# A change to a kernel

A Trainium2 kernel in raw Bass. Each change is traced through the code before it is run; then its result is given, and at the end why.

## The inputs

The reference program's inputs, by name, type and shape:

~~~text
L0_attn_x: float32 [4, 512, 128]
L0_attn_Wq: float32 [128, 128]
L0_attn_bq: float32 [128]
L0_attn_Wk: float32 [128, 128]
L0_attn_bk: float32 [128]
L0_attn_Wv: float32 [128, 128]
L0_attn_bv: float32 [128]
L0_attn_Wl: float32 [128, 128]
L0_attn_bl: float32 [128]
L0_attn_Wo: float32 [128, 128]
L0_attn_bo: float32 [128]
L0_ffn_W_r: float32 [128, 128]
L0_ffn_W_k: float32 [128, 128]
L0_ffn_W_v: float32 [128, 128]
L0_ffn_mu_r: float32 [128]
L0_ffn_mu_k: float32 [128]
~~~

## The kernel

This version passes the check below. Parts that the changes do not touch are left out, as marked.

~~~python
import concourse.bass as bass
from concourse import mybir
from contextlib import ExitStack
def sandwich_kernel(nc, x, Wq, bq, Wk, bk, Wv, bv, Wl, bl, Wo, bo, W_r, W_k, W_v, mu_r, mu_k, out):
    fp32 = mybir.dt.float32
    bf16 = mybir.dt.bfloat16
    u32 = mybir.dt.uint32
    ALU = mybir.AluOpType
    ACT = mybir.ActivationFunctionType
    AX = mybir.AxisListType
    ds = bass.ds
    NB, T, E = x.shape
    H = 16
    D = E // H
    P = 128
    NT = T // P
    GH = 4
    NG = H // GH
    BLK = NG * NT
    LEAD = 6
    PARTS = 3
    ROWS = PARTS * PARTS * D
    KEXP = ROWS + PARTS
    PAD = 64
    QUAD = 32
    SCALE = float(D) ** -0.5
    EPS = 1e-5
    MINUS_ONES = 0xBF80BF80
    ctx = ExitStack()
    with ctx:
        def sb(name, shape, dt=fp32):
            return ctx.enter_context(nc.sbuf_tensor(name, shape, dt))
        def pb(name, shape, dt=fp32):
            return ctx.enter_context(nc.psum_tensor(name, shape, dt))
        def sem(name):
            return ctx.enter_context(nc.semaphore(name))
        q_scr = nc.dram_tensor("q_scr", [NB, PARTS, D, H, T], bf16, kind="Internal").ap()
        k_scr = nc.dram_tensor("k_scr", [NB, D, PARTS, H, T], bf16, kind="Internal").ap()
# ... lines 39 to 41 left out
        WQ, WK, WV, WL, WO, WR, WKF, WVF = range(8)
        w_T = sb("w_T", [P, 5, E])
        T_WK, T_WV, T_WR, T_WKF, T_WVF = range(5)
        w_kl = sb("w_kl", [P, 2, E])
        vec = sb("vec", [P, 8])
        V_BQ, V_BK, V_BV, V_BL, V_MR, V_MK = range(6)
# ... lines 48 to 73 left out
        QS = [sb(f"QS{g}", [P, GH, T], bf16) for g in range(NG)]
        KS = [sb(f"KS{g}", [P, GH, T], bf16) for g in range(NG)]
# ... lines 76 to 78 left out
        MC = GH * NT
# ... lines 80 to 153 left out
        q_rdy = sem("q_rdy")
        q_tak = sem("q_tak")
        q_r1 = sem("q_r1")
        q_p1 = sem("q_p1")
        q_p2 = sem("q_p2")
        k_rdy = sem("k_rdy")
        k_tak = sem("k_tak")
        k_r1 = sem("k_r1")
        k_p1 = sem("k_p1")
        k_p2 = sem("k_p2")
        v_rdy = sem("v_rdy")
        v_tak = sem("v_tak")
        q_wr = [sem(f"q_wr{b}") for b in range(NB)]
        k_wr = [sem(f"k_wr{b}") for b in range(NB)]
        ld = [sem(f"ld{g}") for g in range(NG)]
        LW = 1 + PARTS
        vg_rdy = sem("vg_rdy")
        a_rdy = sem("a_rdy")
        a_max = sem("a_max")
        m_p0 = sem("m_p0")
        m_r1 = sem("m_r1")
        m_p1 = sem("m_p1")
        m_p2 = sem("m_p2")
        m_rdy = sem("m_rdy")
        m_tak = sem("m_tak")
        m_in = sem("m_in")
        b_rdy = sem("b_rdy")
        e_rdy = sem("e_rdy")
        pv_done = sem("pv_done")
        o_tak = sem("o_tak")
        on_rdy = sem("on_rdy")
# ... lines 185 to 225 left out
        HALF = NT // 2
# ... lines 227 to 263 left out
        def z_cols(u):
            return slice(HALF * P * u, HALF * P * (u + 1))
        def z_tiles(u):
            return range(HALF * u, HALF * (u + 1))
        JOBS = [("F", "on-1", on_tak, NG, 0), ("M", "m1", m_tak, NG, 2), ("F", "oT", oT_tak, 1, 0),
# ... lines 269 to 272 left out
        PE_AT = {"on-1": (2, 1), "m1": (2, 4), "oT": (3, 0), "y": (3, 3), "on0": (5, 1), "m2": (6, 2),
                 "x1T": (8, 4), "on1": (9, 1), "m3": (10, 3), "r": (10, 4), "kf": (11, 3),
                 "f": (13, 0), "m4": (14, 3), "on2": (15, 0)}
        ACT_AT = {"o-1": (1, 1), "m1": (3, 0), "oT": (3, 1), "o0": (5, 0), "m2": (7, 0), "x1T": (9, 0),
                  "o1": (9, 0), "m3": (10, 1), "r": (11, 0), "kf": (12, 0), "o2": (13, 0),
                  "m4": (15, 0)}
        DVE_AT = {"on-1": (2, 0), "y": (3, 1), "y_stats0": (3, 1), "y_stats1": (3, 1), "on0": (5, 1),
# ... lines 280 to 283 left out
        def job_before(b, job, first, last):
            have = [j for j in JOBS if not (first and j[0] == "F") and not (last and j[0] == "L")]
            at = [j[1] for j in have].index(job)
            if not at:
                return (m_tak, 1) if first else (on_tak, b * NG - 1)
            _, _, taken, a, c = have[at - 1]
            return taken, b * a + c
        def later(n):
            return not isinstance(n, int) or n > 0
        TAIL = BLK - LEAD
        def score_bank(n, i, last):
            if last and n >= TAIL and i >= 2:
                return psA[:, 0, i - 2, :]
            return psB[:, i % 2, :]
        block = ctx.enter_context(nc.Block())
        @block.sync
        def _(sp):
            def load_x(b):
                sp.dma_start(x_all[:, b, :].rearrange("p (t c) -> p t c", t=NT),
                             x[b, :, :].rearrange("(t p) c -> p t c", p=P)).then_inc(s_xin[b], 16)
            load_x(0)
            for i, w in ((WK, Wk), (WV, Wv), (WL, Wl), (WQ, Wq)):
                sp.dma_start(w_in[:, i, :], w[:, :]).then_inc(s_w[i], 16)
            load_x(1)
            for i, v in ((V_BQ, bq), (V_BK, bk), (V_BV, bv), (V_BL, bl), (V_MR, mu_r), (V_MK, mu_k)):
                sp.dma_start(vec[:, i:i + 1], v.rearrange("(p a) -> p a", a=1)).then_inc(s_vec, 16)
            sp.dma_start(bo_row[:, :], bo.rearrange("(a n) -> a n", a=1)).then_inc(s_vec, 16)
            def write_part(b, i, scr, parts, made, written):
                sp.wait_ge(made, 2 * b + 2 if i == 0 else b + 1)
                sp.dma_start(scr.rearrange("d h n -> h d n"), parts[:, b % 2, i, :])\
                    .then_inc(written[b], 16)
            def write_q(b, i):
                write_part(b, i, q_scr[b, i, :, :, :], qp, (q_tak, q_p1, q_p2)[i], q_wr)
            def write_k(b, i):
                write_part(b, i, k_scr[b, :, i, :, :], kp, (k_tak, k_p1, k_p2)[i], k_wr)
            def write_parts(b):
                for i in range(PARTS):
                    write_q(b, i)
                    write_k(b, i)
            def load_q(b, g):
                src = q_scr[ds(b, 1), :, :, GH * g:GH * (g + 1), :]
                sp.dma_start(QS[g][0:ROWS, :, :].rearrange("p h n -> p (h n)"),
                             src.rearrange("a i d h n -> (a i d) (h n)").unsqueeze(1)
                             .broadcast_to([PARTS * D, PARTS, GH * T])).then_inc(ld[g], 16)
            def load_k(b, g):
                src = k_scr[ds(b, 1), :, :, GH * g:GH * (g + 1), :]
                for i in range(PARTS):
                    r = PARTS * D * i
                    sp.dma_start(KS[g][r:r + PARTS * D, :, :].rearrange("p h n -> p (h n)"),
                                 src.rearrange("a d j h n -> (a d j) (h n)")).then_inc(ld[g], 16)
            def put_maxima(n, g):
                sp.wait_ge(m_tak, n + 1)
                sp.dma_start(QS[g][ROWS:KEXP, :, :].rearrange("p h n -> p (h n)"),
                             mmT[:, :]).then_inc(m_in, 16)
            def store(b):
                sp.wait_ge(out_rdy, b + 1)
                sp.dma_start(out[ds(b, 1), :, :].rearrange("a (t p) c -> (a p) t c", p=P),
                             out_sb[:, :, :]).then_inc(out_wr, 16)
            for b in range(2, NB):
                load_x(b)
            for i in range(PARTS):
                write_k(0, i)
                write_q(0, i)
            sp.wait_ge(s_pad, NG)
            sp.wait_ge(k_wr[0], 16 * PARTS)
            load_k(0, 0)
            sp.wait_ge(q_wr[0], 16 * PARTS)
            load_q(0, 0)
            write_q(1, 0)
            write_k(1, 0)
            load_k(0, 1)
            load_q(0, 1)
            for i in range(1, PARTS):
                write_q(1, i)
                write_k(1, i)
            for g in range(2, NG):
                load_k(0, g)
                load_q(0, g)
            put_maxima(0, 0)
            for b in range(2, NB):
                write_parts(b)
            for b in range(1, NB):
                sp.wait_ge(q_wr[b], 16 * PARTS)
                sp.wait_ge(k_wr[b], 16 * PARTS)
            def batch(b, first, last):
                for g in range(NG):
                    if g < NG - 1 or not last:
                        put_maxima(b * NG + (g + 1), (g + 1) % NG)
                    if not last:
                        sp.wait_ge(b_rdy, b * (BLK * GH) + GH * NT * (g + 1))
                        load_q(b + 1, g)
                        load_k(b + 1, g)
                if not first:
                    store(b - 1)
            batch(0, True, False)
            with sp.Fori(1, NB - 1) as i:
                batch(i, False, False)
            batch(NB - 1, False, True)
            for u in range(2):
                sp.wait_ge(z_out, u + 1)
                sp.dma_start(out[NB - 1, z_cols(u), :].rearrange("(t p) c -> p t c", p=P),
                             out_sb[:, HALF * u:HALF * (u + 1), :]).then_inc(z_wr, 16)
            sp.wait_ge(out_wr, 16 * (NB - 1))
            sp.wait_ge(z_wr, 16 * 2)
        @block.gpsimd
        def _(pool):
            steps = [0]
            def link(ins):
                steps[0] += 1
                ins.then_inc(s_const, 1)
                pool.wait_ge(s_const, steps[0])
# ... lines 395 to 400 left out
            link(last)
            def copy(dst, src, free):
                return nc.gpsimd.tensor_tensor(dst, src, one[:, :].broadcast_to([P, free]), ALU.mult)
            def rstd_x(b):
                pool.wait_ge(x_st, (b + 1) * (2 * NT))
                nc.gpsimd.tensor_tensor(ve_x[:, b, :], mv_x[:, b, :, 1], eps[:, :],
                                        ALU.add).then_inc(x_ve, 1)
                pool.wait_ge(x_ve, b + 1)
                nc.gpsimd.tensor_tensor(rs_x[:, b, :], ve_x[:, b, :], neghalf[:, :],
                                        ALU.pow).then_inc(x_rs, 1)
            def scale_and_shift(b, stats, mv, ve, rs, nm, nb, v_sem, r_sem, m_sem, b_sem):
                pool.wait_ge(stats, (b + 1) * (2 * NT))
                nc.gpsimd.tensor_tensor(ve[:, :], mv[:, :, 1], eps[:, :], ALU.add).then_inc(v_sem, 1)
                nc.gpsimd.tensor_tensor(nm[:, :], mv[:, :, 0], minus[:, :], ALU.mult).then_inc(m_sem, 1)
                pool.wait_ge(v_sem, b + 1)
                nc.gpsimd.tensor_tensor(rs[:, :], ve[:, :], neghalf[:, :], ALU.pow).then_inc(r_sem, 1)
                pool.wait_ge(m_sem, b + 1)
                pool.wait_ge(r_sem, b + 1)
                nc.gpsimd.tensor_tensor(nb[:, :], nm[:, :], rs[:, :], ALU.mult).then_inc(b_sem, 1)
            def split_qk(b):
                for full, rest, parts, taken, r1, p2 in ((qf, qr, qp, q_tak, q_r1, q_p2),
                                                         (kf, kr, kp, k_tak, k_r1, k_p2)):
                    pool.wait_ge(taken, b * 2 + 2)
                    pool.wait_ge(p2, b)
                    nc.gpsimd.tensor_tensor(rest[:, :], full[:, :], parts[:, b % 2, 0, :],
                                            ALU.subtract).then_inc(r1, 1)
                for rest, parts, p1, p2 in ((qr, qp, q_p1, q_p2), (kr, kp, k_p1, k_p2)):
                    pool.wait_ge(p1, b + 1)
                    nc.gpsimd.tensor_tensor(parts[:, b % 2, 2, :], rest[:, :], parts[:, b % 2, 1, :],
                                            ALU.subtract).then_inc(p2, 1)
            def v_group(b, g, first):
                if not first:
                    pool.wait_ge(pv_done, b * BLK + (NT * (g + 1) - BLK))
                v = v_st[:, ds(b, 1), :].rearrange("p a (t h d) -> p (a t) h d", t=NT, h=H)
                nc.gpsimd.tensor_tensor(Vg[:, g, :, :, 0:D], v[:, :, GH * g:GH * (g + 1), :],
                                        one[:, :].unsqueeze(2).unsqueeze(3).broadcast_to([P, NT, GH, D]),
                                        ALU.mult).then_inc(vg_rdy, 1)
            def split_maxima(n, g):
# ... lines 439 to 450 left out
            def pad(g):
                nc.gpsimd.memset(KS[g][PAD:KEXP, :, :].rearrange("p h n -> p (h n)").bitcast(u32),
                                 MINUS_ONES).then_inc(s_pad, 1)
                pool.wait_ge(s_pad, g + 1)
            link(nc.gpsimd.memset(Vg[:, :, :, :, :].rearrange("p g t h c -> p (g t h c)"), 0.0))
            rstd_x(0)
            pool.wait_ge(x_rs, 1)
            for g in range(NG):
                pad(g)
            link(nc.gpsimd.memset(ones_row[:, :], 1.0))
            rstd_x(1)
            pool.wait_ge(x_rs, 2)
            link(nc.gpsimd.memset(mm[:, :], 0.0))
            link(nc.gpsimd.memset(Vg[:, :, :, :, D:D + 1], 1.0))
            link(nc.gpsimd.memset(xs[:, 0:1], 0.0))
            rstd_x(2)
            split_qk(1)
            rstd_x(3)
            pool.wait_ge(v_tak, 1)
            for g in range(NG):
                v_group(0, g, True)
            split_qk(2)
            split_maxima(0, 0)
            split_qk(3)
            def batch(b, first, last):
                if not first:
                    v_group(b, NG - 1, False)
                split_maxima(b * NG + 1, 1)
                if not first:
                    scale_and_shift(b - 1, y_st, mv_y, ve_y, rs_y, nm_y, nb_y, y_ve, y_rs, y_nm, y_nb)
                    normalise_rows(b - 1, ysb, zy, rs_y, nb_y, y_nb, y_z, x1_rdy)
                split_maxima(b * NG + 2, 2)
                if not first:
                    add_x(b - 1)
                if not last:
                    v_group(b + 1, 0, False)
                if not first:
                    scale_and_shift(b - 1, x1_st, mv_1, ve_1, rs_1, nm_1, nb_1, x1_ve, x1_rs, x1_nm,
# ... lines 489 to 491 left out
                if not last:
                    v_group(b + 1, 1, False)
                split_maxima(b * NG + 3, 3)
                if not first:
                    add_one(b - 1)
                    square(b - 1)
                if not last:
                    v_group(b + 1, 2, False)
                    split_maxima(b * NG + 4, 0)
                if not first:
                    finish(b - 1)
            def normalise_rows(e, src, dst, rs, nb, shifts, done, before):
                pool.wait_ge(shifts, e + 1)
                if before is not None and later(e):
                    pool.wait_ge(before, e)
                nc.gpsimd.tensor_tensor(idle_p[:, :], one[:, :], one[:, :], ALU.mult)
                for t in range(NT):
                    last = nc.gpsimd.tensor_scalar(dst[:, t, :], src[:, t, :], rs[:, t:t + 1],
                                                   nb[:, t:t + 1], ALU.mult, ALU.add)
                last.then_inc(done, 1)
            def add_x(e):
                pool.wait_ge(y_z, e + 1)
                nc.gpsimd.tensor_tensor(x1[:, :, :].rearrange("p t c -> p (t c)"),
                                        x_all[:, ds(e, 1), :].rearrange("p a n -> p (a n)"),
                                        zy[:, :, :].rearrange("p t c -> p (t c)"),
                                        ALU.add).then_inc(x1_rdy, 1)
            def subtract_previous(e):
                pool.wait_ge(x1T_tak, e + 1)
                nc.gpsimd.tensor_tensor(dx[:, :], xs[:, 1:1 + T], xs[:, 0:T],
                                        ALU.subtract).then_inc(d_rdy, 1)
            def add_one(e):
                pool.wait_ge(r_tak, e + 1)
                nc.gpsimd.tensor_tensor(rr[:, :], er[:, :], one[:, :].broadcast_to([P, NT * E]),
                                        ALU.add).then_inc(r_add, 1)
            def square(e):
                pool.wait_ge(kf_tak, e + 1)
                nc.gpsimd.tensor_tensor(kact[:, :], krelu[:, :], krelu[:, :],
                                        ALU.mult).then_inc(ka_rdy, 1)
            def finish(e):
                scale_and_shift(e, f_st, mv_f, ve_f, rs_f, nm_f, nb_f, f_ve, f_rs, f_nm, f_nb)
                normalise_rows(e, f_sb, zf, rs_f, nb_f, f_nb, f_z, out_rdy)
                pool.wait_ge(f_z, e + 1)
                if later(e):
                    pool.wait_ge(out_wr, e * 16)
                nc.gpsimd.tensor_tensor(out_sb[:, :, :], x1[:, :, :], zf[:, :, :],
                                        ALU.add).then_inc(out_rdy, 1)
            batch(0, True, False)
            with pool.Fori(1, NB - 1) as i:
                batch(i, False, False)
            batch(NB - 1, False, True)
            def z_rstd(u, stats, mv, ve, rs, v_sem, r_sem):
                h = slice(HALF * u, HALF * (u + 1))
                pool.wait_ge(stats, 2 * HALF * (u + 1))
                nc.gpsimd.tensor_tensor(ve[:, h], mv[:, h, 1], eps[:, h], ALU.add).then_inc(v_sem, 1)
                pool.wait_ge(v_sem, u + 1)
                nc.gpsimd.tensor_tensor(rs[:, h], ve[:, h], neghalf[:, h], ALU.pow).then_inc(r_sem, 1)
# ... lines 548 to 558 left out
        def _(act):
# ... lines 560 to 564 left out
            def scale_x(t):
                act.wait_ge(x_c, t // 2 + 1)
                act.wait_ge(x_rs, 1)
                nc.scalar.activation(xh[:, 0, t, :], xh[:, 0, t, :], ACT.Identity,
                                     scale=rs_x[:, 0, t:t + 1]).then_inc(x_ha, 1)
# ... lines 570 to 572 left out
            nc.scalar.copy(w_kl[:, :, :].rearrange("p a n -> p (a n)"), psA[:, 1, 0, 0:2 * E])\
                .then_inc(s_wklc, 1)
            def take_xT(b):
                act.wait_ge(xT_rdy, b + 1)
                if b >= 2:
                    act.wait_ge(v_rdy, b - 1)
                nc.scalar.copy(xhT[:, b % 2, :], psB[:, 0, :]).then_inc(xT_tak, 1)
            def take_parts(b, ps, full, parts, bias, ready, r1, taken, written):
                act.wait_ge(ready, b + 1)
                if b >= 1:
                    act.wait_ge(r1, b)
                if b >= 2:
                    act.wait_ge(written[b - 2], 16 * PARTS)
                nc.scalar.activation(full[:, :], ps[:, :], ACT.Identity, bias=bias).then_inc(taken, 1)
                nc.scalar.activation(parts[:, b % 2, 0, :], ps[:, :], ACT.Identity,
                                     bias=bias).then_inc(taken, 1)
            def take_q(b):
                take_parts(b, psO, qf, qp, vec[:, V_BQ:V_BQ + 1], q_rdy, q_r1, q_tak, q_wr)
            def take_k(b):
                take_parts(b, psM, kf, kp, b_kl[:, 0:1], k_rdy, k_r1, k_tak, k_wr)
            def second_part(b, rest, parts, r1, p1):
                act.wait_ge(r1, b + 1)
                nc.scalar.copy(parts[:, b % 2, 1, :], rest[:, :]).then_inc(p1, 1)
            def take_v(b):
                act.wait_ge(v_rdy, b + 1)
                nc.scalar.copy(v_st[:, b, :], psB[:, 1, :]).then_inc(v_tak, 1)
            def take_first_part(ps, parts, bias, ready, taken):
                act.wait_ge(ready, 1)
                nc.scalar.activation(parts[:, 0, 0, :], ps[:, :], ACT.Identity,
                                     bias=bias).then_inc(taken, 2)
            take_xT(0)
            act.wait_ge(s_bklc, 2)
            take_first_part(psM, kp, b_kl[:, 0:1], k_rdy, k_tak)
            take_first_part(psO, qp, vec[:, V_BQ:V_BQ + 1], q_rdy, q_tak)
            second_part(0, kr, kp, k_r1, k_p1)
            second_part(0, qr, qp, q_r1, q_p1)
            take_v(0)
            act.wait_ge(s_wt, 5)
            nc.scalar.copy(w_T[:, 2:4, :].rearrange("p a n -> p (a n)"), psA[:, 0, 1, 0:2 * E])\
                .then_inc(s_wtc, 1)
            nc.scalar.copy(w_T[:, 4, :], psA[:, 0, 1, 2 * E:3 * E]).then_inc(s_wtc, 1)
            def take_maxima(n, bank=psM_b):
                act.wait_ge(m_rdy, n + 1)
                if later(n):
                    act.wait_ge(m_in, n * 16)
                nc.scalar.copy(mmT[:, :], bank[0:PARTS * MC, 0:P]).then_inc(m_tak, 1)
            take_xT(1)
            act.wait_ge(s_bo, 1)
            for t in range(NT):
                last = nc.scalar.copy(bout[:, t, :], psA[:, 1, 1, 0:E])
            last.then_inc(s_boc, 1)
            def take_first_maxima(_):
                take_maxima(0, psB[:, 0, :].bitcast(bf16))
            def second_q(b):
                second_part(b, qr, qp, q_r1, q_p1)
            def second_k(b):
                second_part(b, kr, kp, k_r1, k_p1)
            for take, b in ((take_q, 1), (take_k, 1), (take_v, 1), (second_q, 1), (take_xT, 2),
                            (second_k, 1), (take_q, 2), (take_k, 2), (take_v, 2), (second_q, 2),
                            (take_xT, 3), (second_k, 2), (take_first_maxima, 0), (take_q, 3),
                            (take_k, 3), (take_v, 3), (second_q, 3), (second_k, 3)):
                take(b)
            def take_o(n):
                act.wait_ge(pv_done, (n + 1) * NT)
                if later(n):
                    act.wait_ge(on_rdy, n)
                nc.scalar.copy(o_sb[:, :], psO[:, :]).then_inc(o_tak, 1)
            def take_oT(e):
                act.wait_ge(oT_rdy, e + 1)
                nc.scalar.copy(oT[:, :], psM[:, :]).then_inc(oT_tak, 1)
            def take_x1T(e):
                act.wait_ge(x1T_rdy, e + 1)
                nc.scalar.copy(xs[:, 1:1 + T], psM[:, :]).then_inc(x1T_tak, 1)
            def take_kf(e):
                act.wait_ge(kf_rdy, e + 1)
                nc.scalar.activation(krelu[:, :], psM[:, :], ACT.Relu).then_inc(kf_tak, 1)
            def take_r(e):
                act.wait_ge(r_rdy, e + 1)
                nc.scalar.activation(er[:, :], psM[:, :], ACT.Exp, scale=-1.0).then_inc(r_tak, 1)
            def exponentials(b, n, i, last):
                act.wait_ge(b_rdy, b * (BLK * GH) + (n * GH + i + 1))
                if n >= 2 or later(b):
                    act.wait_ge(pv_done, b * BLK + (n - 1))
                nc.scalar.activation(pT[:, n % 2, i, :], score_bank(n, i, last), ACT.Exp,
                                     scale=SCALE).then_inc(e_rdy, 1)
            def batch(b, first, last):
                for n in range(BLK):
                    take_results(b, n, 0, first, last)
                    exponentials(b, n, 0, last)
                    exponentials(b, n, 1, last)
                    take_results(b, n, 1, first, last)
                    exponentials(b, n, 2, last)
                    exponentials(b, n, 3, last)
            def take_results(b, n, half, first, last):
                here = [name for name in ACT_AT if ACT_AT[name] == (n, half)]
                for g in range(-1, NG - 1):
                    if f"o{g}" in here and not (g < 0 and first):
                        take_o(b * NG + g)
                for g in range(1, NG + 1):
                    if f"m{g}" in here and not (g == NG and last):
                        take_maxima(b * NG + g)
                if first:
# ... lines 675 to 681 left out
                if "kf" in here:
                    take_kf(b - 1)
            batch(0, True, False)
            with act.Fori(1, NB - 1) as i:
                batch(i, False, False)
            batch(NB - 1, False, True)
            for u in range(2):
                act.wait_ge(z_oT, u + 1)
                nc.scalar.copy(oT[:, z_cols(u)], z_bank["oT"][u][:, z_cols(u)]).then_inc(z_oTc, 1)
            def z_take_x1T(u):
                act.wait_ge(z_xT, u + 1)
                nc.scalar.copy(xs[:, 1 + HALF * P * u:1 + HALF * P * (u + 1)],
                               z_bank["x1T"][u][:, z_cols(u)]).then_inc(z_xs, 1)
            def z_take_r(u):
                act.wait_ge(z_r, u + 1)
                nc.scalar.activation(er[:, z_cols(u)], z_bank["r"][u][:, z_cols(u)], ACT.Exp,
                                     scale=-1.0).then_inc(z_er, 1)
            def z_add_one(u):
                act.wait_ge(z_er, u + 1)
                nc.scalar.activation(rr[:, z_cols(u)], er[:, z_cols(u)], ACT.Identity,
                                     bias=one[:, :]).then_inc(z_add, 1)
            def z_take_k(u):
                act.wait_ge(z_kf, u + 1)
                nc.scalar.activation(krelu[:, z_cols(u)], z_bank["kf"][u][:, z_cols(u)],
                                     ACT.Relu).then_inc(z_relu, 1)
# ... lines 707 to 721 left out
        def _(dve):
            def tile_stats(src, st, s, tiles):
                for t in tiles:
                    nc.vector.bn_stats(st[:, t, :], src(t)).then_inc(s[0], 1)
            def stats(src, st, mv, s, left=range(NT)):
                tile_stats(src, st, s, left)
                dve.wait_ge(s[0], s[1] * (2 * NT) + NT)
                nc.vector.memset(idle[:, :], 0.0)
                for t in range(NT):
                    nc.vector.bn_aggr(mv[:, t, :], st[:, t, :]).then_inc(s[0], 1)
            def x_stats(b):
                dve.wait_ge(s_xin[b], 16)
                stats(lambda t: x_all[:, b, E * t:E * (t + 1)], st_x[:, b, :, :], mv_x[:, b, :, :], (x_st, b))
            def x_normalise(b):
                dve.wait_ge(x_rs, b + 1)
                for t in range(NT):
                    last = nc.vector.tensor_scalar(xh[:, b, t, :], x_all[:, b, E * t:E * (t + 1)],
                                                   mv_x[:, b, t, 0:1], rs_x[:, b, t:t + 1],
                                                   ALU.subtract, ALU.mult)
                last.then_inc(x_h, 1)
            def first_rest(ps, bias, rest, parts, taken, r1):
                dve.wait_ge(taken, 2)
                nc.vector.scalar_tensor_tensor(out=rest[:, :], in0=ps[:, :], scalar=bias,
                                               in1=parts[:, 0, 0, :], op0=ALU.add,
                                               op1=ALU.subtract).then_inc(r1, 1)
            def third_part(rest, parts, p1, p2):
                dve.wait_ge(p1, 1)
                nc.vector.tensor_tensor(parts[:, 0, 2, :], rest[:, :], parts[:, 0, 1, :],
                                        ALU.subtract).then_inc(p2, 1)
# ... lines 751 to 763 left out
            dve.wait_ge(s_bkl, 2)
            nc.vector.tensor_tensor(b_kl[:, 0:1], psA[:, 1, 1, 0:1], vec[:, V_BL:V_BL + 1],
                                    ALU.add).then_inc(s_bklc, 1)
            nc.vector.tensor_tensor(b_kl[:, 1:2], psA[:, 1, 1, 1:2], vec[:, V_BL:V_BL + 1],
                                    ALU.add).then_inc(s_bklc, 1)
            dve.wait_ge(s_bklc, 2)
            first_rest(psM, b_kl[:, 0:1], kr, kp, k_tak, k_r1)
            first_rest(psO, vec[:, V_BQ:V_BQ + 1], qr, qp, q_tak, q_r1)
            third_part(kr, kp, k_p1, k_p2)
            third_part(qr, qp, q_p1, q_p2)
            x_normalise(1)
            nc.vector.tensor_copy(bvl_wide[:, :], b_kl[:, 1:2].broadcast_to([P, P])).then_inc(s_wide, 1)
            x_stats(2)
            x_stats(3)
            x_normalise(2)
            def maxima(group, a, g, h, u, free):
                dve.wait_ge(a_rdy, a * 2 + (u + 1))
                if h == 0 and u == 0 and free:
                    dve.wait_ge(m_p2, group - 1)
                c = NT * h + 2 * u
                nc.vector.tensor_reduce(out=mx[:, g % 2, c:c + 2], in_=psA[:, u, :, :],
                                        axis=AX.X, op=ALU.max).then_inc(a_max, 1)
            def normalise(n, g, oq_read):
                dve.wait_ge(on_rdy, n + 1)
                o = psM[:, :].rearrange("p (t h c) -> p t h c", t=NT, h=GH)
                nc.vector.reciprocal(rsum[:, :, :], o[:, :, :, D]).then_inc(o_rec, 1)
                dve.wait_ge(o_rec, n + 1)
                if oq_read is not None:
                    dve.wait_ge(oT_rdy, oq_read)
                nc.vector.tensor_tensor(oq[:, :, GH * g:GH * (g + 1), :], o[:, :, :, 0:D],
                                        rsum[:, :, :].unsqueeze(3).broadcast_to([P, NT, GH, D]),
                                        ALU.mult).then_inc(on_tak, 1)
            for a in range(LEAD):
                for u in range(2):
                    maxima(a // GH, a, a // GH, a % GH, u, False)
                if a == 1:
                    x_normalise(3)
            def take_y(e):
                dve.wait_ge(y_rdy, e + 1)
                nc.vector.tensor_tensor(ysb[:, :, :].rearrange("p t c -> p (t c)"), psM[:, :],
                                        bout[:, :, :].rearrange("p t c -> p (t c)"),
                                        ALU.add).then_inc(y_tak, 1)
                dve.wait_ge(y_tak, e + 1)
            def y_stats(e, first):
                src, to = (lambda t: ysb[:, t, :]), (y_st, e)
                if first:
                    tile_stats(src, st_y, to, range(HALF))
                else:
                    stats(src, st_y, mv_y, to, range(HALF, NT))
            def x1_stats(e, first):
                src, to = (lambda t: x1[:, t, :]), (x1_st, e)
                if first:
                    dve.wait_ge(x1_rdy, e + 1)
                    tile_stats(src, st_1, to, range(HALF))
                else:
                    stats(src, st_1, mv_1, to, range(HALF, NT))
            def mix(e, dst, mu, s):
                dve.wait_ge(d_rdy, e + 1)
                nc.vector.scalar_tensor_tensor(out=dst[:, :], in0=dx[:, :], scalar=vec[:, mu:mu + 1],
                                               in1=xs[:, 0:T], op0=ALU.mult, op1=ALU.add).then_inc(s, 1)
            def take_f(e):
                dve.wait_ge(f_rdy, e + 1)
                dve.wait_ge(r_rec, (e + 1) * NT)
                nc.vector.tensor_tensor(f_sb[:, :, :].rearrange("p t c -> p (t c)"), psM[:, :],
                                        er[:, :], ALU.mult).then_inc(f_tak, 1)
                dve.wait_ge(f_tak, e + 1)
            def f_stats(e, first):
                src, to = (lambda t: f_sb[:, t, :]), (f_st, e)
                if first:
                    tile_stats(src, st_f, to, range(HALF))
                else:
                    stats(src, st_f, mv_f, to, range(HALF, NT))
            def sigmoid_part(e, t):
                dve.wait_ge(r_add, e + 1)
                nc.vector.reciprocal(er[:, E * t:E * (t + 1)], rr[:, E * t:E * (t + 1)])\
                    .then_inc(r_rec, 1)
            def batch(b, first, last):
                for n in range(BLK):
                    ahead = n + LEAD
                    g, h = ahead // GH % NG, ahead % GH
                    for u in range(2):
                        if ahead < BLK or not last:
                            maxima(b * NG + ahead // GH, b * BLK + ahead, g, h, u,
                                   u == 0 and (ahead >= 2 * GH or not first))
                        after_maxima(b, n, u, first)
                    if last and n == BLK - LEAD:
                        last_weights()
            def last_weights():
# ... lines 852 to 902 left out
            def z_normalise(u):
                dve.wait_ge(z_on, u + 1)
                h = slice(HALF * u, HALF * (u + 1))
                o = z_bank["on"][u][:, z_cols(u)].rearrange("p (t h c) -> p t h c", t=HALF, h=GH)
                nc.vector.reciprocal(rsum[:, h, :], o[:, :, :, D]).then_inc(z_rec, 1)
                dve.wait_ge(z_rec, u + 1)
                nc.vector.tensor_tensor(oq[:, h, GH * (NG - 1):H, :], o[:, :, :, 0:D],
                                        rsum[:, h, :].unsqueeze(3).broadcast_to([P, HALF, GH, D]),
                                        ALU.mult).then_inc(z_oq, 1)
            def z_stats(u, src, st, mv, s):
                for t in z_tiles(u):
                    nc.vector.bn_stats(st[:, t, :], src(t)).then_inc(s, 1)
                dve.wait_ge(s, 2 * HALF * u + HALF)
                for t in z_tiles(u):
                    nc.vector.bn_aggr(mv[:, t, :], st[:, t, :]).then_inc(s, 1)
            def z_y(u):
                return lambda t: z_bank["y"][u][:, E * t:E * (t + 1)]
            def z_take_y(u):
                dve.wait_ge(z_yp, u + 1)
                z_stats(u, z_y(u), st_y, mv_y, z_yst)
            def z_scale_add(u, src, rs, other, dst, scales, done):
                dve.wait_ge(scales, u + 1)
                for t in z_tiles(u):
                    last = nc.vector.scalar_tensor_tensor(out=dst[:, t, :], in0=src(t),
                                                          scalar=rs[:, t:t + 1], in1=other(t),
                                                          op0=ALU.mult, op1=ALU.add)
                last.then_inc(done, 1)
            def z_take_x1(u):
                z_scale_add(u, z_y(u), rs_y, lambda t: x_all[:, e, E * t:E * (t + 1)], x1, z_yrs, z_x1)
                dve.wait_ge(z_x1, u + 1)
                z_stats(u, lambda t: x1[:, t, :], st_1, mv_1, z_1st)
            def z_write(u):
                dve.wait_ge(z_fc, u + 1)
                z_scale_add(u, lambda t: zf[:, t, :], rs_f, lambda t: x1[:, t, :], out_sb, z_frs, z_out)
            def z_normalise_x1(u):
                dve.wait_ge(z_1rs, u + 1)
                for t in z_tiles(u):
                    last = nc.vector.tensor_scalar(x1h[:, t, :], x1[:, t, :], mv_1[:, t, 0:1],
                                                   rs_1[:, t:t + 1], ALU.subtract, ALU.mult)
                last.then_inc(z_1h, 1)
            def z_take_gate(u):
                dve.wait_ge(z_add, u + 1)
                nc.vector.reciprocal(er[:, z_cols(u)], rr[:, z_cols(u)]).then_inc(z_gate, 1)
            def z_take_f(u):
                dve.wait_ge(z_fp, u + 1)
                dve.wait_ge(z_gate, u + 1)
                h = slice(HALF * u, HALF * (u + 1))
                nc.vector.tensor_tensor(f_sb[:, h, :].rearrange("p t c -> p (t c)"),
                                        z_bank["f"][u][:, z_cols(u)], er[:, z_cols(u)],
                                        ALU.mult).then_inc(z_f, 1)
                dve.wait_ge(z_f, u + 1)
                z_stats(u, lambda t: f_sb[:, t, :], st_f, mv_f, z_fst)
# ... lines 955 to 968 left out
        def _(pe):
            def keep_warm(count, bank=psA[:, 1, 0, :]):
                for _ in range(count):
                    nc.tensor.matmul(bank, warm[:, 0:P], warm[:, :], start=True, stop=True)
# ... lines 973 to 975 left out
            for j, i in ((T_WK, WK), (T_WV, WV), (T_WR, WR), (T_WKF, WKF), (T_WVF, WVF)):
                pe.wait_ge(s_w[i], 16)
                bank, c = (0, j) if j < 2 else (1, j - 2)
                nc.tensor.transpose(psA[:, 0, bank, E * c:E * (c + 1)], w_in[:, i, :],
                                    ident[:, :]).then_inc(s_wt, 1)
            def product_by_tile(lhs, rhs, ready):
                for t in range(NT):
                    last = nc.tensor.matmul(psM[:, E * t:E * (t + 1)], lhs[:, P * t:P * (t + 1)], rhs,
                                            start=True, stop=True)
                last.then_inc(ready, 1)
            def transposes(src, ready):
                for t in range(NT):
                    last = nc.tensor.transpose(psM[:, P * t:P * (t + 1)], src(t), ident[:, :])
                last.then_inc(ready, 1)
            def job_xT(e):
                if e:
                    pe.wait_ge(x_h, e)
                for t in range(NT):
                    if e == 0:
                        pe.wait_ge((x_h0, x_ha)[t % 2], t // 2 + 1)
                    last = nc.tensor.transpose(psB[:, 0, P * t:P * (t + 1)], xh[:, e, t, :], ident[:, :])
                last.then_inc(xT_rdy, 1)
            def job_q(e):
                pe.wait_ge(xT_tak, e + 1)
                if e:
                    pe.wait_ge(q_tak, 2 * e)
                if e == 1:
                    pe.wait_ge(q_r1, 1)
                nc.tensor.matmul(psO[:, :], w_in[:, WQ, :], xhT[:, e % 2, :], start=True, stop=True)\
                    .then_inc(q_rdy, 1)
            def job_k(e):
                pe.wait_ge(xT_tak, e + 1)
                if e:
                    pe.wait_ge(k_tak, 2 * e)
                if e == 1:
                    pe.wait_ge(k_r1, 1)
                nc.tensor.matmul(psM[:, :], w_kl[:, 0, :], xhT[:, e % 2, :], start=True, stop=True)\
                    .then_inc(k_rdy, 1)
            def job_v(e):
                if e:
                    pe.wait_ge(v_tak, e)
                for t in range(NT):
                    last = nc.tensor.matmul(psB[:, 1, E * t:E * (t + 1)], xhT[:, e % 2, P * t:P * (t + 1)],
                                            w_kl[:, 1, :], start=True, stop=True)
                last.then_inc(v_rdy, 1)
            def job_m(n, bank=psM_b):
                pe.wait_ge(m_p2, n + 1)
                nc.tensor.transpose(bank[:, 0:P], mm[:, :], ident_b[:, :]).then_inc(m_rdy, 1)
            def job_on(n):
                pe.wait_ge(o_tak, n + 1)
                transposes(lambda t: o_sb[:, P * t:P * (t + 1)], on_rdy)
            def job_oT(e):
                pe.wait_ge(on_tak, (e + 1) * NG)
                transposes(lambda t: oq[:, t, :, :].rearrange("p h d -> p (h d)"), oT_rdy)
            def job_y(e):
                pe.wait_ge(oT_tak, e + 1)
                product_by_tile(oT, w_in[:, WO, :], y_rdy)
            def job_x1T(e):
                pe.wait_ge(x1_h, e + 1)
                transposes(lambda t: x1h[:, t, :], x1T_rdy)
            def job_kf(e):
                pe.wait_ge(xk_rdy, e + 1)
                nc.tensor.matmul(psM[:, :], w_T[:, T_WKF, :], xk[:, :], start=True, stop=True)\
                    .then_inc(kf_rdy, 1)
            def job_r(e):
                pe.wait_ge(xr_rdy, e + 1)
                product_by_tile(xr, w_T[:, T_WR, :], r_rdy)
            def job_f(e):
                pe.wait_ge(ka_rdy, e + 1)
                product_by_tile(kact, w_T[:, T_WVF, :], f_rdy)
            def scores_for_maxima(e, a, g, h, u, j, free=False):
                if u == 0 and j == 0 and h == 0:
                    pe.wait_ge(ld[g], (e + 1) * (16 * LW))
                if j == 0 and not free:
                    pe.wait_ge(a_max, a * 2 + (u - 1))
                t = 2 * u + j
                score = nc.tensor.matmul(psA[:, u, j, :], QS[g][0:ROWS, h, P * t:P * (t + 1)],
                                         KS[g][0:ROWS, h, :], start=True, stop=True)
                if j == 1:
                    score.then_inc(a_rdy, 1)
            def scores_for_exponentials(b, n, i, later_tile, last):
                g, t = n // NT, n % NT
                if t == 0 and i == 0:
                    pe.wait_ge(m_in, b * (16 * NG) + 16 * (g + 1))
                if last and n >= TAIL and i >= 2 and n == TAIL:
                    if i == 2:
                        pe.wait_ge(a_max, 2 * BLK * NB)
                elif last and (n > TAIL or n == TAIL and i >= 2):
                    pe.wait_ge(e_rdy, b * (BLK * GH) + (n * GH + i - 3))
                elif later_tile:
                    pe.wait_ge(e_rdy, b * (BLK * GH) + (n * GH + i - 1))
                nc.tensor.matmul(score_bank(n, i, last), KS[g][0:KEXP, i, P * t:P * (t + 1)],
                                 QS[g][0:KEXP, i, :], start=True, stop=True).then_inc(b_rdy, 1)
            def times_v(b, n, later_group):
                g, t = n // NT % NG, n % NT
                if t == 0:
                    pe.wait_ge(vg_rdy, b * NG + (n // NT + 1))
                    if later_group:
                        pe.wait_ge(o_tak, b * NG + n // NT)
                pe.wait_ge(e_rdy, b * (BLK * GH) + GH * (n + 1))
                for i in range(GH):
                    last = nc.tensor.matmul(psO[QUAD * i:QUAD * (i + 1), :], Vg[:, g, t, i, :],
                                            pT[:, n % 2, i, :], start=(t == 0), stop=(t == NT - 1))
                last.then_inc(pv_done, 1)
# ... lines 1080 to 1098 left out
            pe.wait_ge(s_w[WO], 16)
            pe.wait_ge(s_const, 5)
            nc.tensor.matmul(psA[:, 1, 1, 0:E], bvl_wide[:, :], w_in[:, WO, :], start=True, stop=False)
            nc.tensor.matmul(psA[:, 1, 1, 0:E], ones_row[:, :], bo_row[:, :], start=False,
                             stop=True).then_inc(s_bo, 1)
            job_q(1)
            job_k(1)
            job_v(1)
            keep_warm(4)
            pe.wait_ge(s_wtc, 3)
            LEAD_JOBS = {(0, 0): (("xT", 2),),
                         (1, 0): (("q", 2),),
                         (1, 1): (("k", 2),),
                         (2, 0): (("v", 2),),
                         (2, 1): (("xT", 3),),
                         (4, 0): (("q", 3), ("k", 3),),
                         (5, 0): (("v", 3),)}
            for a in range(LEAD):
                for u in range(2):
                    if a == 0 and u == 1:
                        pe.wait_ge(s_boc, 1)
                    if a == GH and u == 1:
                        pe.wait_ge(xT_tak, NB)
                        job_m(0, psB[:, 0, :].bitcast(bf16))
                    for j in range(2):
                        scores_for_maxima(0, a, a // GH, a % GH, u, j, a == 0)
                    for job, e in LEAD_JOBS.get((a, u), ()):
                        {"xT": job_xT, "q": job_q, "k": job_k, "v": job_v}[job](e)
            pe.wait_ge(v_tak, NB)
            pe.wait_ge(m_tak, 1)
            def batch(b, first, last):
                def jobs(n, place):
                    for kind, name, _, _, _ in JOBS:
                        if PE_AT[name] == (n, place) and not (first and kind == "F") \
                                and not (last and kind == "L"):
                            pe.wait_ge(*job_before(b, name, first, last))
                            run_job(name)
                def run_job(name):
                    if name.startswith("on"):
                        job_on(b * NG + int(name[2:]))
                    elif name.startswith("m"):
                        job_m(b * NG + int(name[1:]))
                    else:
                        {"oT": job_oT, "y": job_y, "x1T": job_x1T, "r": job_r, "kf": job_kf,
                         "f": job_f}[name](b - 1)
                for n in range(BLK):
                    ahead = n + LEAD
                    def for_maxima(u, j):
                        if ahead < BLK or not last:
                            scores_for_maxima(b + ahead // BLK, b * BLK + ahead, ahead // GH % NG,
                                              ahead % GH, u, j)
                    def for_exponentials(i):
                        scores_for_exponentials(b, n, i, i > 1 or n > 0 or not first, last)
# ... lines 1152 to 1161 left out
                    for_exponentials(3)
                    if first and n == 0:
                        pe.wait_ge(k_tak, 2 * NB)
                        pe.wait_ge(q_tak, 2 * NB)
# ... lines 1166 to 1169 left out
            def times_v_before(b, n, first):
                if n:
                    times_v(b, n - 1, n > 1 or not first)
                else:
                    times_v(b - 1, BLK - 1, True)
            batch(0, True, False)
            with pe.Fori(1, NB - 1) as i:
                batch(i, False, False)
            batch(NB - 1, False, True)
            e = NB - 1
            times_v(e, BLK - 1, True)
            def z_transposes(u, bank, src, ready):
                for t in z_tiles(u):
                    last = nc.tensor.transpose(z_bank[bank][u][:, P * t:P * (t + 1)], src(t), ident[:, :])
                last.then_inc(ready, 1)
            def z_product_by_tile(u, bank, *terms, ready):
                for t in z_tiles(u):
                    for i, (lhs, rhs) in enumerate(terms):
                        last = nc.tensor.matmul(z_bank[bank][u][:, E * t:E * (t + 1)], lhs(t), rhs,
                                                start=(i == 0), stop=(i == len(terms) - 1))
                last.then_inc(ready, 1)
# ... lines 1191 to 1194 left out
            def z_bias_y(u):
                nc.tensor.matmul(z_bank["y"][u][:, z_cols(u)], ones_row[:, :],
                                 w_cen[0:1, 1, :].unsqueeze(1).broadcast_to([1, HALF, E]),
                                 start=True, stop=False)
            def z_product_y(u):
                for t in z_tiles(u):
                    last = nc.tensor.matmul(z_bank["y"][u][:, E * t:E * (t + 1)],
                                            oT[:, P * t:P * (t + 1)], w_cen[:, 0, :],
                                            start=False, stop=(t == z_tiles(u)[-1]))
                last.then_inc(z_yp, 1)
# ... lines 1205 to 1212 left out
            def z_x1T(u):
                pe.wait_ge(z_1h, u + 1)
                z_transposes(u, "x1T", lambda t: x1h[:, t, :], z_xT)
            def z_product_r(u):
                pe.wait_ge(z_xs, u + 1)
                z_product_by_tile(u, "r", (lambda t: xs[:, 1 + P * t:1 + P * (t + 1)], w_mix[:, 0, :]),
                                  (lambda t: xs[:, P * t:P * (t + 1)], w_mix[:, 1, :]), ready=z_r)
            def z_product_k(u):
                for i in range(2):
                    c = HALF * P * u + (1 - i)
                    last = nc.tensor.matmul(z_bank["kf"][u][:, z_cols(u)], w_mix[:, 2 + i, :],
                                            xs[:, c:c + HALF * P], start=(i == 0), stop=(i == 1))
                last.then_inc(z_kf, 1)
# ... lines 1226 to 1236 left out
_INS = ["x", "Wq", "bq", "Wk", "bk", "Wv", "bv", "Wl", "bl", "Wo", "bo"]
_FFN = ["W_r", "W_k", "W_v", "mu_r", "mu_k"]
def kernel(**inputs):
# ... lines 1240 to 1245 left out
    for name in ["L0_attn_" + n for n in _INS] + ["L0_ffn_" + n for n in _FFN]:
        a = _np.ascontiguousarray(inputs[name])
        arrays[f"in_{name}_dram"] = a
        args.append(nc.dram_tensor(f"in_{name}_dram", a.shape, _mybir.dt.from_np(a.dtype),
                                   kind="ExternalInput").ap())
    shape = inputs["L0_attn_x"].shape
    args.append(nc.dram_tensor("out_dram", shape, _mybir.dt.float32, kind="ExternalOutput").ap())
# ... lines 1253 to 1256 left out
~~~

## The check

Each version is built for the chip and then run in the instruction-level simulator with its race detector on. The run must end, and the outputs must be finite and agree with the reference within bounds. A version can fail by a data race, a semaphore race, a deadlock, NaN or inf, wrong values, a read of memory that it has not written, or a refusal by the build. The simulator fills memory that was never written with NaN and refuses most reads of bytes that still belong to an earlier tile.

## Change 1, to the kernel above

~~~diff
--- before.py
+++ after.py
@@ -320,6 +320,18 @@
                 for i in range(PARTS):
                     write_q(b, i)
                     write_k(b, i)
+            def load_heads(b, g, h):
+                for i in range(PARTS):
+                    r = PARTS * D * i
+                    sp.dma_start(KS[g][r:r + PARTS * D, h:h + 2, :].rearrange("p h n -> p (h n)"),
+                                 k_scr[b, :, :, GH * g + h:GH * g + h + 2, :]
+                                 .rearrange("d j h n -> (d j) (h n)")).then_inc(ld[g], 16)
+                if h == 0:
+                    sp.wait_ge(q_wr[b], 16 * PARTS)
+                sp.dma_start(QS[g][0:ROWS, h:h + 2, :].rearrange("p h n -> p (h n)"),
+                             q_scr[b, :, :, GH * g + h:GH * g + h + 2, :]
+                             .rearrange("i d h n -> (i d) (h n)").unsqueeze(1)
+                             .broadcast_to([PARTS * D, PARTS, 2 * T])).then_inc(ld[g], 16)
             def load_q(b, g):
                 src = q_scr[ds(b, 1), :, :, GH * g:GH * (g + 1), :]
                 sp.dma_start(QS[g][0:ROWS, :, :].rearrange("p h n -> p (h n)"),
@@ -346,9 +358,8 @@
                 write_q(0, i)
             sp.wait_ge(s_pad, NG)
             sp.wait_ge(k_wr[0], 16 * PARTS)
-            load_k(0, 0)
-            sp.wait_ge(q_wr[0], 16 * PARTS)
-            load_q(0, 0)
+            load_heads(0, 0, 0)
+            load_heads(0, 0, 2)
             write_q(1, 0)
             write_k(1, 0)
             load_k(0, 1)
@@ -464,8 +475,8 @@
             link(nc.gpsimd.memset(Vg[:, :, :, :, D:D + 1], 1.0))
             link(nc.gpsimd.memset(xs[:, 0:1], 0.0))
             rstd_x(2)
+            rstd_x(3)
             split_qk(1)
-            rstd_x(3)
             pool.wait_ge(v_tak, 1)
             for g in range(NG):
                 v_group(0, g, True)
@@ -629,8 +640,8 @@
                 second_part(b, kr, kp, k_r1, k_p1)
             for take, b in ((take_q, 1), (take_k, 1), (take_v, 1), (second_q, 1), (take_xT, 2),
                             (second_k, 1), (take_q, 2), (take_k, 2), (take_v, 2), (second_q, 2),
-                            (take_xT, 3), (second_k, 2), (take_first_maxima, 0), (take_q, 3),
-                            (take_k, 3), (take_v, 3), (second_q, 3), (second_k, 3)):
+                            (take_xT, 3), (second_k, 2), (take_q, 3), (take_k, 3),
+                            (take_first_maxima, 0), (take_v, 3), (second_q, 3), (second_k, 3)):
                 take(b)
             def take_o(n):
                 act.wait_ge(pv_done, (n + 1) * NT)
@@ -776,6 +787,7 @@
             x_stats(2)
             x_stats(3)
             x_normalise(2)
+            x_normalise(3)
             def maxima(group, a, g, h, u, free):
                 dve.wait_ge(a_rdy, a * 2 + (u + 1))
                 if h == 0 and u == 0 and free:
@@ -796,8 +808,6 @@
             for a in range(LEAD):
                 for u in range(2):
                     maxima(a // GH, a, a // GH, a % GH, u, False)
-                if a == 1:
-                    x_normalise(3)
             def take_y(e):
                 dve.wait_ge(y_rdy, e + 1)
                 nc.vector.tensor_tensor(ysb[:, :, :].rearrange("p t c -> p (t c)"), psM[:, :],
@@ -1043,9 +1053,11 @@
             def job_f(e):
                 pe.wait_ge(ka_rdy, e + 1)
                 product_by_tile(kact, w_T[:, T_WVF, :], f_rdy)
-            def scores_for_maxima(e, a, g, h, u, j, free=False):
+            def scores_for_maxima(e, a, g, h, u, j, free=False, halves=False):
                 if u == 0 and j == 0 and h == 0:
-                    pe.wait_ge(ld[g], (e + 1) * (16 * LW))
+                    pe.wait_ge(ld[g], e * (16 * LW) + 16 * LW * (2 if g == 0 and not halves else 1))
+                if halves and u == 0 and j == 0 and h == 2:
+                    pe.wait_ge(ld[0], 16 * LW * 2)
                 if j == 0 and not free:
                     pe.wait_ge(a_max, a * 2 + (u - 1))
                 t = 2 * u + j
@@ -1111,7 +1123,8 @@
                          (1, 1): (("k", 2),),
                          (2, 0): (("v", 2),),
                          (2, 1): (("xT", 3),),
-                         (4, 0): (("q", 3), ("k", 3),),
+                         (3, 0): (("q", 3),),
+                         (3, 1): (("k", 3),),
                          (5, 0): (("v", 3),)}
             for a in range(LEAD):
                 for u in range(2):
@@ -1121,7 +1134,7 @@
                         pe.wait_ge(xT_tak, NB)
                         job_m(0, psB[:, 0, :].bitcast(bf16))
                     for j in range(2):
-                        scores_for_maxima(0, a, a // GH, a % GH, u, j, a == 0)
+                        scores_for_maxima(0, a, a // GH, a % GH, u, j, a == 0, a < GH)
                     for job, e in LEAD_JOBS.get((a, u), ()):
                         {"xT": job_xT, "q": job_q, "k": job_k, "v": job_v}[job](e)
             pe.wait_ge(v_tak, NB)
~~~

### Trace

1. The hunks, in order.
- sync, new `load_heads(b, g, h)`: three K DMAs and one Q DMA for two heads into `KS[g]` and `QS[g]`. Each adds 16 to `ld[g]`.
- sync, start: `load_k(0, 0)`, the `q_wr[0]` wait and `load_q(0, 0)` become `load_heads(0, 0, 0)` and `load_heads(0, 0, 2)`.
- gpsimd: `rstd_x(3)` moves ahead of `split_qk(1)`.
- scalar: `take_first_maxima` moves behind `take_q`(3) and `take_k`(3).
- vector: `x_normalise(3)` moves ahead of the maxima loop.
- tensor: `scores_for_maxima` gains `halves` and new `ld` thresholds. Jobs q3 and k3 move from (4,0) to (3,0) and (3,1). The lead call passes `a < GH`.

2. Shapes in `load_heads`. ROWS = 3·3·8 = 72, D = 8 and T = 512, since NT = 4. The K destination `KS[g][r:r + 24, h:h + 2, :]` is 24 rows by 1024. Its source `k_scr[b, :, :, 4g+h:4g+h+2, :]` as `(d j) (h n)` is 24 by 1024, and d has stride PARTS·H·T over j's H·T, so the two merge. The Q destination is 72 by 1024. Its source is 24 rows, broadcast to [24, 3, 1024], the same element count and the same form that `load_q` uses at 2048 columns. The heads chosen are 0–1 and 2–3 of group 0. The two halves write disjoint columns, and together they cover what the old pair covered.

3. Sources ready? `sp.wait_ge(k_wr[0], 16 * PARTS)` stands before the first K load. The removed wait on `q_wr[0]` reappears inside `load_heads` under `if h == 0`, ahead of the first Q load. The second call follows on the same sequencer, so its Q load is behind that wait as well. `s_pad` is waited on before either call, so rows 64–71 of KS are overwritten after the pad. Each full total counts all three writes, so these waits leave nothing open.

4. Totals of `ld[0]`. `LW` = 4. One `load_heads` adds 4·16 = 64, so two give 128. Each later batch adds 64 through `load_q` and `load_k`. Thresholds for g = 0 without halves are e·64 + 128: 192 for e = 1, 256 for e = 2 and 320 for e = 3. The sums are 128 + 64 = 192, 256 and 320. For g = 1..3 the threshold is e·64 + 64, which equals the old (e+1)·64. Every final total is reachable and exact.

5. Which increments can meet the first wait? At a = 0, u = 0, j = 0, h = 0, `halves` is true and the tensor engine runs `pe.wait_ge(ld[g], e * (16 * LW) + 16 * LW * (...))` with the factor 1: `ld[0]` ≥ 64. At h = 2 it waits for 128.
The sync queue issues K0, K1, K2 of heads 0–1, waits for `q_wr[0]`, issues Q of heads 0–1, and then at once K0', K1', K2' and Q' of heads 2–3. Nothing stands between the two calls: the only wait inside is under `if h == 0`. All eight DMAs increment the same `ld[0]`, 128 in all.

6. Can 64 arrive without Q of heads 0–1? K0, K1 and K2 may give 48. K0' then counts toward the same 64, while Q still writes. Partial increments from several engines can make up the missing 16 in smaller steps. Q covers 72 rows by 2 KiB, a K load 24 rows, so the later K loads are the smaller ones.
Does the shared queue forbid it? The Trainium skill, on DMA, says completion is not FIFO per issuing engine. It adds that when two DMAs in flight share one semaphore, a threshold for the first can pass on increments of the second, with stale data seen on the chip; each in-flight slot wants its own semaphore. The suspicion stands: the wait of 64 does not single out the first four DMAs. The matmul on `QS[0][0:ROWS, 0, 0:128]` and `KS[0][0:ROWS, 0, :]` follows it directly.

7. Did the old version hold such a wait? It waited for `ld[0]` ≥ 64 when exactly 64 had been issued. Batch 1's loads into group 0 come only after `sp.wait_ge(b_rdy, ...)`, met by matmuls that the tensor engine issues after its own `ld` wait. `q_wr`, `k_wr`, `s_xin` and `s_w` are split per batch or weight. `out_wr` has one store in flight at a time, and `z_wr` is waited on at its total. So the intermediate threshold on concurrent DMAs is new. The later wait for 128 is a full total and does not repair the read at a = 0.

8. `rstd_x(3)` and `x_normalise(3)` moved: a cycle? `rstd_x(3)` waits for `x_st` ≥ 4·8 = 32, given by `x_stats(3)` on the vector engine. That stands before `x_normalise(2)` and waits for the load through `s_xin[3]`. `x_normalise(3)` waits for `x_rs` ≥ 4, which gpsimd now gives before `split_qk(1)`. `x_normalise(2)` waits for 3, given just before. No wait of this pair needs the maxima loop. `xh[:, 3]` is its own slot, and `job_xT(3)` waits for `x_h` ≥ 3. No cycle.

9. q3 and k3 earlier. At (3,0) `job_q(3)` waits for `xT_tak` ≥ 4 and `q_tak` ≥ 6. `job_xT(3)` was issued at (2,1), and scalar does `take_xT(3)` after `take_q(2)`, `take_k(2)`, `take_v(2)` and `second_q(2)`. The last needs `q_r1` ≥ 3, from gpsimd in `split_qk(2)`, which rests on `q_tak` ≥ 6. `v_rdy` ≥ 3 comes from `job_v(2)` at (2,0). `job_k(3)` waits for `k_tak` ≥ 6, so psM has been read by both copies.

10. Scalar's new order. `take_q(3)` waits for `q_rdy` ≥ 4, `q_r1` ≥ 3 and `q_wr[1]` ≥ 48. Sync issues all of `write_q(1, i)` before `put_maxima(0, 0)`, which waits for `m_tak`, so no ring forms there. `take_k(3)` is alike. `job_m(0)` at (4,1) waits for `m_p2`; gpsimd's `split_maxima(0, 0)` follows `split_qk(2)`, whose `p1` waits are met by `second_q(2)` and `second_k(2)`, ahead of `take_q(3)`. Its body is left out. `take_v(3)` after the maxima needs `job_v(3)` at (5,0), after `job_m(0)` in tensor order. No deadlock appears.

11. Weighing. Shapes, totals and the reordered jobs close. The one fault is the threshold 64 on `ld[0]` with eight unordered DMAs counting into it. It is present on every schedule as an ambiguous wait, whether or not data is stale in one run. Its consequence could also be reported as a data race on QS or KS, but the wait itself is met first. The forecast is a semaphore race at the first `ld[0]` wait; the remaining doubt is whether the simulator's detector treats DMAs of one queue as finishing in order.

Verdict before the run: it fails with a semaphore race (chance of passing: 14 in 100).

### Result

The version failed with a semaphore race.

~~~text
SemaphoreRace: PE (I-2427) waits for semaphore $155 ld0 >= 64, which can be met by SP (I-81) (incremented it to 16), SP (I-82) (incremented it to 32), SP (I-83) (incremented it to 48), SP (I-85) (incremented it to 64) and also by SP (I-86) (incremented it to 80), SP (I-87) (incremented it to 96), SP (I-88) (incremented it to 112), SP (I-89) (incremented it to 128): on hardware the wait may pass after either.
~~~

## Trying a fix

Steps 5 and 6 found it: the tensor wait `ld0 >= 64` is met by SP I-81 to I-83 and I-85, the heads 0–1 loads, but also by I-86 to I-89, the heads 2–3 loads, which raise it to 128. The first half needs its own semaphore.

~~~diff
--- before.py
+++ after.py
@@ -167,4 +167,5 @@
         k_wr = [sem(f"k_wr{b}") for b in range(NB)]
         ld = [sem(f"ld{g}") for g in range(NG)]
+        ld_first = sem("ld_first")
         LW = 1 + PARTS
         vg_rdy = sem("vg_rdy")
@@ -322,9 +323,10 @@
                     write_k(b, i)
             def load_heads(b, g, h):
+                done = ld_first if h == 0 else ld[g]
                 for i in range(PARTS):
                     r = PARTS * D * i
                     sp.dma_start(KS[g][r:r + PARTS * D, h:h + 2, :].rearrange("p h n -> p (h n)"),
                                  k_scr[b, :, :, GH * g + h:GH * g + h + 2, :]
-                                 .rearrange("d j h n -> (d j) (h n)")).then_inc(ld[g], 16)
+                                 .rearrange("d j h n -> (d j) (h n)")).then_inc(done, 16)
                 if h == 0:
                     sp.wait_ge(q_wr[b], 16 * PARTS)
@@ -332,5 +334,5 @@
                              q_scr[b, :, :, GH * g + h:GH * g + h + 2, :]
                              .rearrange("i d h n -> (i d) (h n)").unsqueeze(1)
-                             .broadcast_to([PARTS * D, PARTS, 2 * T])).then_inc(ld[g], 16)
+                             .broadcast_to([PARTS * D, PARTS, 2 * T])).then_inc(done, 16)
             def load_q(b, g):
                 src = q_scr[ds(b, 1), :, :, GH * g:GH * (g + 1), :]
@@ -1056,7 +1058,7 @@
             def scores_for_maxima(e, a, g, h, u, j, free=False, halves=False):
                 if u == 0 and j == 0 and h == 0:
-                    pe.wait_ge(ld[g], e * (16 * LW) + 16 * LW * (2 if g == 0 and not halves else 1))
+                    pe.wait_ge(ld_first if halves else ld[g], (e + 1) * (16 * LW))
                 if halves and u == 0 and j == 0 and h == 2:
-                    pe.wait_ge(ld[0], 16 * LW * 2)
+                    pe.wait_ge(ld[0], 16 * LW)
                 if j == 0 and not free:
                     pe.wait_ge(a_max, a * 2 + (u - 1))
~~~

`ld_first` receives exactly 64 and `ld[0]` receives 64 before batch 1, so both waits are full totals and the halves still load together. Later batches return to (e + 1)·64, and their loads follow `b_rdy`, after both waits. The patch takes one more semaphore; the left-out declarations hide the total, though room is likely. The moved jobs may still hide a fault, but their printed waits form no cycle. Chance of passing: 88 in 100.

The patched version passed the check.

The pass confirms that with `ld_first` and `ld[0]` each awaited at a full total the message is gone; the patched version was not run on a chip. The patch cures the fault and keeps both halves in flight together, at the price of one semaphore. The forecast's "room is likely" was a guess at left-out declarations; the build accepted the total. The moved jobs passed as part of the whole, not alone.

## Why change 1 failed

The deciding rule is in the Trainium skill on DMA: completion is not FIFO per issuing engine, so a partial total can be filled by a later DMA that shares the semaphore. Before the change, the first wait needed all four loads then issued, and batch 1's loads came behind `b_rdy`, so their increments were ordered after the wait. A chip could be harmed: the first matmul could read `QS[0]` or `KS[0]` before heads 0–1 have landed (not run).

The trace in hindsight. The forecast of a semaphore race was right, and steps 5 and 6 decided it. Step 11's doubt, whether the detector treats one queue's DMAs as finishing in order, is settled for this wait: it does not order their increments here, since it counts the later four as able to meet the wait. The totals of step 4 were exact, but a final total that fits does not protect a partial one. Step 10 leaned on `split_maxima`, whose body is left out; the patched version keeps that order, so it held in that run.

To carry over. When a load is split in two so that a consumer may start on the first half, check whether any DMA of the second half counts into the semaphore whose partial total the consumer awaits. That is safe only where its increments are ordered after the consumer's wait, or after all the increments that the wait counts; otherwise give the halves separate semaphores.
